# A change to a kernel

A Trainium2 kernel in raw Bass. Each change is traced through the code before it is run; then its result is given, and at the end why.

## The reference

~~~python
import numpy as np
import jax
import jax.numpy as jnp
def _softmax(x, axis=-1):
    return jax.nn.softmax(x, axis=axis)
def _gelu(x):
    return jax.nn.gelu(x, approximate=True)
def _silu(x):
    return jax.nn.silu(x)
def _sigmoid(x):
    return jax.nn.sigmoid(x)
def _layernorm(x, axis=-1, eps=1e-05):
    m = jnp.mean(x, axis=axis, keepdims=True)
    v = jnp.var(x, axis=axis, keepdims=True)
    return (x - m) / jnp.sqrt(v + eps)
def _scatter_add(tgt, idx, src, axis=0):
    return tgt.at[idx].add(src)
def _segment_sum(src, seg, n):
    return jax.ops.segment_sum(src, seg, n)
kernel_name = 'mk_adj_ffn_d1_adj_r2_e00a68'
def setup_inputs(seed: int=0):
    np.random.seed(seed)
    _w = jnp.asarray
    def _rec_inputs():
        import jax
        import jax.numpy as jnp
        _gk = jax.random.key(seed)
        x = -8.776e-05 + 1 * jax.random.normal(jax.random.fold_in(_gk, 1), (10000, 128), jnp.float32)
        _w = (1.0 + jnp.arange(10000, dtype=jnp.float32)) ** (-0.5)
        _w = _w / _w.mean()
        _pij = jnp.clip(0.0008 * _w[:, None] * _w[None, :], 0.0, 1.0)
        _a = jax.random.uniform(jax.random.fold_in(_gk, 2), (10000, 10000)) < _pij
        _a = jnp.logical_or(_a, jnp.eye(10000, dtype=bool))
        _af = _a.astype(jnp.float32)
        _af = _af * jax.random.uniform(jax.random.fold_in(_gk, 3), (10000, 10000), jnp.float32, 0.05, 1)
        adj = _af
        return (x, adj)
    x, adj = _rec_inputs()
    def _L0_gnn_setup():
        import jax, jax.numpy as jnp
        import numpy as np
        N_USER = 10000
        N_ITEM = 10000
        HID = 128
        key = jax.random.key(seed)
        k1, k2, k3, k4, k5, k6, k7 = jax.random.split(key, 7)
        scale = 1.0 / np.sqrt(HID)
        return {'user_feat': jax.random.normal(k1, (N_USER, HID), dtype=jnp.float32), 'item_feat': jax.random.normal(k2, (N_ITEM, HID), dtype=jnp.float32), 'adj': jax.random.uniform(k3, (N_USER, N_ITEM), dtype=jnp.float32), 'W_item': jax.random.uniform(k4, (HID, HID), dtype=jnp.float32, minval=-scale, maxval=scale), 'b_item': jax.random.uniform(k5, (HID,), dtype=jnp.float32, minval=-scale, maxval=scale), 'W_user': jax.random.uniform(k6, (HID, HID), dtype=jnp.float32, minval=-scale, maxval=scale), 'b_user': jax.random.uniform(k7, (HID,), dtype=jnp.float32, minval=-scale, maxval=scale)}
    _L0_gnn_all = _L0_gnn_setup()
    _L0_gnn_in = {k: v for k, v in _L0_gnn_all.items() if k in ('item_feat', 'W_item', 'b_item', 'W_user', 'b_user')}
    del _L0_gnn_all
    def _L0_ffn_setup():
        import math
        import jax, jax.numpy as jnp
        import numpy as np
        CAPACITY_FACTOR = 1.25
        key = jax.random.key(seed)
        ks = jax.random.split(key, 5)
        B, L, D, F, E = (8, 4096, 128, 512, 8)
        h = jax.random.normal(ks[0], (B, L, D), dtype=jnp.float32)
        gate_w = jax.random.normal(ks[1], (D, E), dtype=jnp.float32) * 0.02
        gate_b = jnp.zeros((E,), dtype=jnp.float32)
        w1 = jax.random.normal(ks[2], (E, D, F), dtype=jnp.float32) * (1.0 / math.sqrt(D))
        b1 = jnp.zeros((E, F), dtype=jnp.float32)
        w2 = jax.random.normal(ks[3], (E, F, D), dtype=jnp.float32) * (1.0 / math.sqrt(F))
        b2 = jnp.zeros((E, D), dtype=jnp.float32)
        return {'h': h, 'gate_w': gate_w, 'gate_b': gate_b, 'w1': w1, 'b1': b1, 'w2': w2, 'b2': b2}
    _L0_ffn_all = _L0_ffn_setup()
    _L0_ffn_in = {k: v for k, v in _L0_ffn_all.items() if k in ('gate_w', 'gate_b', 'w1', 'b1', 'w2', 'b2')}
    del _L0_ffn_all
    return {'x': x, 'adj': adj, 'L0_gnn_item_feat': _L0_gnn_in['item_feat'], 'L0_gnn_W_item': _L0_gnn_in['W_item'], 'L0_gnn_b_item': _L0_gnn_in['b_item'], 'L0_gnn_W_user': _L0_gnn_in['W_user'], 'L0_gnn_b_user': _L0_gnn_in['b_user'], 'L0_ffn_gate_w': _L0_ffn_in['gate_w'], 'L0_ffn_gate_b': _L0_ffn_in['gate_b'], 'L0_ffn_w1': _L0_ffn_in['w1'], 'L0_ffn_b1': _L0_ffn_in['b1'], 'L0_ffn_w2': _L0_ffn_in['w2'], 'L0_ffn_b2': _L0_ffn_in['b2']}
def reference(x, adj, L0_gnn_item_feat, L0_gnn_W_item, L0_gnn_b_item, L0_gnn_W_user, L0_gnn_b_user, L0_ffn_gate_w, L0_ffn_gate_b, L0_ffn_w1, L0_ffn_b1, L0_ffn_w2, L0_ffn_b2):
    import jax
    import jax.numpy as jnp
    def _L0_gnn_ref(user_feat, item_feat, adj, W_item, b_item, W_user, b_user):
        import jax, jax.numpy as jnp
        import numpy as np
        N_USER = 10000
        N_ITEM = 10000
        HID = 128
        h = item_feat @ W_item.T + b_item
        b = user_feat @ W_user.T + b_user
        return jax.nn.relu(adj @ h + b)
    def _L0_ffn_ref(h, gate_w, gate_b, w1, b1, w2, b2):
        import math
        import jax, jax.numpy as jnp
        import numpy as np
        CAPACITY_FACTOR = 1.25
        B, L, D = h.shape
        E = gate_w.shape[1]
        T = B * L
        C = max(1, math.ceil(CAPACITY_FACTOR * T / E))
        x = h.reshape(T, D)
        logits = x @ gate_w + gate_b
        probs = jax.nn.softmax(logits, axis=-1)
        idx = jnp.argmax(probs, axis=-1)
        prb = jnp.take_along_axis(probs, idx[:, None], axis=1)[:, 0]
        one_hot = jax.nn.one_hot(idx, E, dtype=jnp.float32)
        pos = (jnp.cumsum(one_hot, axis=0) * one_hot).sum(-1).astype(jnp.int32) - 1
        kept = pos < C
        pos_safe = jnp.where(kept, pos, C)
        buf = jnp.zeros((E, C, D), dtype=h.dtype).at[idx, pos_safe].set(x, mode='drop')
        hmid = jax.nn.relu(jnp.einsum('ecd,edf->ecf', buf, w1) + b1[:, None, :])
        ybuf = jnp.einsum('ecf,efd->ecd', hmid, w2) + b2[:, None, :]
        pos_g = jnp.minimum(pos, C - 1)
        y_tok = ybuf[idx, pos_g] * (prb * kept)[:, None]
        y = y_tok.reshape(B, L, D)
        y = jnp.nan_to_num(y, nan=0.0, posinf=10000.0, neginf=-10000.0)
        return y
    x = x + _L0_gnn_ref(_layernorm(x, axis=-1), L0_gnn_item_feat, adj, L0_gnn_W_item, L0_gnn_b_item, L0_gnn_W_user, L0_gnn_b_user)
    x = x + _L0_ffn_ref(_layernorm(x, axis=-1)[None], L0_ffn_gate_w, L0_ffn_gate_b, L0_ffn_w1, L0_ffn_b1, L0_ffn_w2, L0_ffn_b2)[0]
    return x
_drawn_inputs = setup_inputs
def setup_inputs(seed=0):
    import zlib
    import numpy as np
    out = dict(_drawn_inputs(seed))
    spreads = {'L0_ffn_gate_b': (0.0, 0.1), 'L0_ffn_b1': (0.0, 0.8), 'L0_ffn_b2': (0.0, 0.701)}
    factors = {}
    for name, (base, spread) in spreads.items():
        noise = np.random.default_rng([zlib.crc32(name.encode()), seed]).standard_normal(out[name].shape)
        drawn = base * np.exp(spread * noise) if base else spread * noise
        out[name] = jnp.asarray(drawn.astype(out[name].dtype))
    for name, factor in factors.items():
        out[name] = (out[name] * factor).astype(out[name].dtype)
    return out
~~~

## The kernel

This version passes the check below. Parts that the changes do not touch are left out, as marked.

~~~python
import concourse.bass as bass
from concourse import mybir
from contextlib import ExitStack
P = 128
T = 10000
N = 10000
D = 128
E = 8
F = 512
FC = F // P
C = 1563
EPS = 1e-5
U = 500
NB = T // U
TP = 125
TJ = U // TP
KT = N // P
REST = N - KT * P
CT = 2
FULL = KT // CT
CHUNKS = FULL + 1
PER_ROW = 26
# ... lines 23 to 25 left out
ROWS = 112
BLOCKS = 14
CP = ROWS * BLOCKS
GROUPS = [4, 4, 3, 3]
GFIRST = [0, 4, 8, 11]
G = len(GROUPS)
# ... lines 32 to 39 stand in the diff
def build(nc, adj_main, adj_rest, x, item_t, const, weights, w1, w2, out):
    f32, f32r, i32 = mybir.dt.float32, mybir.dt.float32r, mybir.dt.int32
    ALU, ACT, AX = mybir.AluOpType, mybir.ActivationFunctionType, mybir.AxisListType.X
    slots = nc.dram_tensor("slots", (E * CP, W), f32, kind="Internal").ap()
    x_v = x.rearrange("(u p j) d -> u p j d", p=TP, j=TJ)
    out_v = out.rearrange("(u p j) d -> u p j d", p=TP, j=TJ)
    slots_v = slots.rearrange("(e p b) w -> e p b w", e=E, p=ROWS)
    slots_b = slots.rearrange("(e p b) w -> e b p w", e=E, p=ROWS)
    y_all = nc.dram_tensor("y_all", (E, P, CP), f32, kind="Internal").ap()
    def wait_alone(engine, semaphore, value):
        if type(value) is not int:
            engine.compute_val(value)
        engine.wait_ge(consts_in, 32)
        engine.wait_ge(semaphore, value)
    def stream(ctx, cst, wgt):
        def sb(name, shape, dt=f32):
            return ctx.enter_context(nc.sbuf_tensor(name, shape, dt))
        def pb(name, shape):
            return ctx.enter_context(nc.psum_tensor(name, shape, f32))
        def sem(name):
            return ctx.enter_context(nc.semaphore(name))
        h_hi = sb("h_hi", [P, (KT + 1) * D], f32r)
        h_lo = sb("h_lo", [P, (KT + 1) * D], f32r)
        raw = [sb(f"raw{i}", [P, CT * U]) for i in range(RAW)]
        raw_rest = sb("raw_rest", [P, U])
# ... lines 65 to 71 stand in the diff
        st1 = sb("st1", [TP, TJ, 6])
        st2 = sb("st2", [TP, TJ, 6])
        mv1 = sb("mv1", [TP, TJ, 2])
        mv2 = sb("mv2", [TP, TJ, 2])
# ... lines 76 to 83 stand in the diff
        eps = sb("eps", [P, 1])
        logit = sb("logit", [TP, TJ, E])
        lmax = sb("lmax", [TP, TJ])
# ... lines 87 to 95 left out
        before = sb("before", [TP, TJ, E])
# ... lines 97 to 99 left out
        slot_i = sb("slot_i", [TP, TJ], i32)
        tok = sb("tok", [TP, TJ])
        most = sb("most", [TP, 1])
        most_i = sb("most_i", [TP, 1], i32)
# ... lines 104 to 106 left out
        ps_x2 = pb("ps_x2", [P, U])
        ps_l = pb("ps_l", [TP, 64])
        ps_h = [pb(f"ps_h{i}", [P, CT * D]) for i in range(2)]
        zeroed, filled, fill_set = sem("zeroed"), sem("filled"), sem("fill_set")
        raw_full = [sem(f"raw_full{i}") for i in range(RAW)]
        rest_full = sem("rest_full")
        itm_full = [sem(f"itm_full{i}") for i in range(4)]
        x_full = [sem(f"x_full{i}") for i in range(2)]
        hi_ready, lo_ready, chunk_done, user_added = sem("hi_ready"), sem("lo_ready"), sem("chunk_done"), sem("user_added")
        h_made, hhi_ready, hlo_ready = sem("h_made"), sem("hhi_ready"), sem("hlo_ready")
        st1_ready, mv1_ready, std1_ready, rstd1_ready = sem("st1_ready"), sem("mv1_ready"), sem("std1_ready"), sem("rstd1_ready")
        xn1_ready, xn1_turned, xn1t_ready = sem("xn1_ready"), sem("xn1_turned"), sem("xn1t_ready")
        relu_ready, relu_turned, x1_ready, x1_stored = sem("relu_ready"), sem("relu_turned"), sem("x1_ready"), sem("x1_stored")
        st2_ready, mv2_ready, std2_ready, rstd2_ready = sem("st2_ready"), sem("mv2_ready"), sem("std2_ready"), sem("rstd2_ready")
        xn2_ready, xn2_turned, xn2t_ready, logits_made = sem("xn2_ready"), sem("xn2_turned"), sem("xn2t_ready"), sem("logits_made")
        route = sem("route")
        shifted_ready, exp_ready, rowsum_ready, counts_made = sem("shifted_ready"), sem("exp_ready"), sem("rowsum_ready"), sem("counts_made")
        slots_ready, scattered = sem("slots_ready"), sem("scattered")
        most_ready = sem("most_ready")
        placed, summed, set_up = sem("placed"), sem("summed"), sem("set_up")
        ROUTE_STEPS = 16
        ident = cst[:, IDENT:IDENT + P]
        def blocks(e, body):
            body(0, 0)
            body(1, 1)
            with e.Fori(1, NB // 2) as i:
                body(i * 2, 0)
                body(i * 2 + 1, 1)
# ... lines 135 to 140 left out
        def _(sp):
# ... lines 142 to 147 left out
            def body(u, par):
                first = type(u) is int and u == 0
                if not (type(u) is int and u < 2):
                    sp.wait_ge(x1_ready, u - 1)
                sp.dma_start(xin[par][:], x_v[u]).then_inc(x_full[par], 16)
                for c in range(FULL):
                    if first:
                        load_item(c)
                    if not (first and c < RAW):
                        sp.wait_ge(lo_ready, u * CHUNKS + (c - RAW + 1))
                    row, at = c * CT // PER_ROW, c * CT % PER_ROW
                    sp.dma_start(raw[c % RAW][:], adj_main[u, row, :, at * U:(at + CT) * U]).then_inc(raw_full[c % RAW], 16)
                    if c == 10:
                        if first:
                            sp.wait_ge(zeroed, 1)
                        else:
                            sp.wait_ge(lo_ready, u * CHUNKS)
                        sp.dma_start(raw_rest[0:REST, :], adj_rest[u, :, :]).then_inc(rest_full, 16)
                    if c == 6 and not (type(u) is int and u < 2):
                        store_x1(u - 2)
# ... lines 168 to 174 stand in the diff
                most = sp.value_load(most_i[0:1, 0:1])
                with sp.If(most > C):
                    sp.dma_start(out_v[v], pay[:, :, 0:D]).then_inc(x1_stored, 16)
                with sp.Else():
                    sp.sem_inc(x1_stored, 16)
            blocks(sp, body)
# ... lines 181 to 187 left out
        def _(act):
            def h_high(c):
                act.wait_ge(h_made, c + 1)
                rows, n, at = (P, CT * D, c * CT * D) if c < FULL else (REST, D, KT * D)
                nc.scalar.activation(h_hi[0:rows, at:at + n], ps_h[c % 2][0:rows, 0:n], ACT.Copy).then_inc(hhi_ready, 1)
            def split_high(u, c):
# ... lines 194 to 198 left out
                if not (type(u) is int and u == 0 and c < SPLIT):
                    act.wait_ge(chunk_done, u * CHUNKS + (c - SPLIT + 1))
                nc.scalar.activation(a_hi[c % SPLIT][:, 0:tiles(c) * U], source(c), ACT.Copy).then_inc(hi_ready, 1)
            def relu(v, par):
                act.wait_ge(chunk_done, (v + 1) * CHUNKS)
                if not (type(v) is int and v == 0):
                    act.wait_ge(relu_turned, v)
                nc.scalar.activation(rt[:], acc[par][:], ACT.Relu, bias=wgt[:, BUSER:BUSER + 1]).then_inc(relu_ready, 1)
            def std_1(u):
                act.wait_ge(mv1_ready, u + 1)
                nc.scalar.activation(std1[:], mv1[:, :, 1], ACT.Sqrt, bias=eps[0:TP, :]).then_inc(std1_ready, 1)
            def std_2(v):
                act.wait_ge(mv2_ready, v + 1)
                nc.scalar.activation(std2[:], mv2[:, :, 1], ACT.Sqrt, bias=eps[0:TP, :]).then_inc(std2_ready, 1)
# ... lines 213 to 217 left out
            def copy_xn2t(v):
                act.wait_ge(xn2_turned, v + 1)
                if not (type(v) is int and v == 0):
                    act.wait_ge(logits_made, v)
                nc.scalar.activation(xn2t[:], ps_x2[:], ACT.Copy).then_inc(xn2t_ready, 1)
# ... lines 223 to 225 left out
            def body(u, par):
                first = type(u) is int and u == 0
                for c in range(CHUNKS):
                    split_high(u, c)
                    if first and c + 1 < CHUNKS:
                        h_high(c + 1)
                    if c == 3 and not first:
                        relu(u - 1, 1 - par)
                    if c == 13:
                        std_1(u)
                        if not first:
                            std_2(u - 1)
                    if c == 23:
                        copy_xn1t(u)
                    if c == 20 and not first:
                        copy_xn2t(u - 1)
                    if c == 26 and not first:
                        exp_(u - 1)
# ... lines 244 to 246 left out
            blocks(act, body)
# ... lines 248 to 252 left out
        def _(dve):
            nc.vector.memset(raw_rest[:], 0.0).then_inc(zeroed, 1)
            nc.vector.memset(eps[:], EPS)
            nc.vector.memset(carry[:], 0.0)
            nc.vector.memset(h_hi[:, KT * D:].bitcast(f32), 0.0)
# ... lines 258 to 264 stand in the diff
            def h_low(c):
                dve.wait_ge(hhi_ready, c + 1)
                rows, n, at = (P, CT * D, c * CT * D) if c < FULL else (REST, D, KT * D)
                nc.vector.tensor_tensor(h_lo[0:rows, at:at + n], ps_h[c % 2][0:rows, 0:n],
                                        h_hi[0:rows, at:at + n].bitcast(f32), ALU.subtract).then_inc(hlo_ready, 1)
# ... lines 270 to 274 left out
            def stats_1(u, par):
                dve.wait_ge(x_full[par], (u + (2 - par)) * 8)
                for j in range(TJ):
                    last = nc.vector.bn_stats(st1[:, j, :], xin[par][:, j, :])
                last.then_inc(st1_ready, 1)
                wait_alone(dve, st1_ready, u + 1)
                for j in range(TJ):
                    last = nc.vector.bn_aggr(mv1[:, j, :], st1[:, j, :])
                last.then_inc(mv1_ready, 1)
            def norm_1(u, par):
                dve.wait_ge(std1_ready, u + 1)
                nc.vector.reciprocal(rstd1[:], std1[:]).then_inc(rstd1_ready, 1)
                dve.wait_ge(rstd1_ready, u + 1)
                if not (type(u) is int and u == 0):
                    dve.wait_ge(xn1_turned, u)
                for j in range(TJ):
                    last = nc.vector.tensor_scalar(xn1[:, j, :], xin[par][:, j, :], mv1[:, j, 0:1], rstd1[:, j:j + 1],
                                                   ALU.subtract, ALU.mult)
                last.then_inc(xn1_ready, 1)
            def add_x1(v, par):
                dve.wait_ge(relu_turned, v + 1)
                if not (type(v) is int and v == 0):
                    dve.wait_ge(scattered, v * (16 * TJ))
                    dve.wait_ge(x1_stored, v * 16)
                nc.vector.tensor_tensor(pay[:, :, 0:D], ps_r[:], xin[par][:], ALU.add).then_inc(x1_ready, 1)
            def stats_2(v):
                dve.wait_ge(x1_ready, v + 1)
                for j in range(TJ):
                    last = nc.vector.bn_stats(st2[:, j, :], pay[:, j, 0:D])
                last.then_inc(st2_ready, 1)
                wait_alone(dve, st2_ready, v + 1)
                for j in range(TJ):
                    last = nc.vector.bn_aggr(mv2[:, j, :], st2[:, j, :])
# ... lines 308 to 320 stand in the diff
                return a.unsqueeze(2).to_broadcast([TP, TJ, E])
            steps = [0]
            def step(v, instruction):
# ... lines 324 to 333 left out
            def softmax(v):
                dve.wait_ge(exp_ready, v + 1)
                step(v, nc.vector.reduce_sum(esum[:], ex[:], AX))
                step(v, nc.vector.reciprocal(rsum[:], esum[:]))
                step(v, nc.vector.tensor_tensor(prob[:], ex[:], wide(rsum[:]), ALU.mult))
                step(v, nc.vector.reduce_max(pay[:, :, PROB], prob[:], AX))
            def choose(v):
                step(v, nc.vector.tensor_tensor(cand[:], prob[:], wide(pay[:, :, PROB]), ALU.is_equal))
                step(v, nc.vector.tensor_tensor(cand[:], cand[:], cst[0:TP, REV:REV + TJ * E].rearrange("p (j e) -> p j e", e=E), ALU.mult))
# ... lines 343 to 351 left out
            def address(v):
                nc.vector.tensor_tensor(carry[:], carry[:], ps_l[:, 40:40 + E], ALU.add)
                nc.vector.tensor_scalar(over[:], before[:], float(C), float(NOWHERE), ALU.is_ge, ALU.mult)
                step(v, nc.vector.tensor_tensor(where[:], before[:], cst[0:TP, EOFF:EOFF + TJ * E].rearrange("p (j e) -> p j e", e=E), ALU.add))
                step(v, nc.vector.tensor_tensor(where[:], where[:], over[:], ALU.add))
            def slots_of(v):
                nc.vector.tensor_copy(pay_i[:, :, TOKEN], tok[:])
                nc.vector.tensor_scalar(tok[:], tok[:], float(U), None, ALU.add)
                nc.vector.tensor_tensor(where[:], where[:], onehot[:], ALU.mult).then_inc(placed, 1)
# ... lines 361 to 367 left out
            def body(u, par):
                first = type(u) is int and u == 0
                for c in range(CHUNKS):
                    split_low(u, c)
                    if first and c + 1 < CHUNKS:
                        h_low(c + 1)
                    if c == 2:
                        stats_1(u, par)
                    if c == 17:
                        norm_1(u, par)
                    if not first:
                        if c == 8:
                            add_x1(u - 1, 1 - par)
                        if c == 10:
                            stats_2(u - 1)
                        if c == 15:
                            norm_2(u - 1)
                        if c == 24:
                            gate_shift(u - 1)
                        if c == 27:
                            softmax(u - 1)
                        if c == 28:
                            choose(u - 1)
                        if c == 29:
                            count_rows(u - 1)
                        if c == 32:
                            place(u - 1)
                        if c == 33:
                            address(u - 1)
                        if c == 34:
                            slots_of(u - 1)
# ... lines 399 to 411 left out
        def _(pe):
            def make_h(c):
# ... lines 414 to 417 left out
                for k in range(tiles(c)):
# ... lines 419 to 422 left out
                    last = nc.tensor.matmul(o, cst[:, ONES:ONES + rows], wgt[:, BITEM:BITEM + D], start=False, stop=True)
                last.then_inc(h_made, 1)
            def products(u, par, c):
                if type(u) is int and u == 0:
                    pe.wait_ge(hlo_ready, c + 1)
                pe.wait_ge(lo_ready, u * CHUNKS + (c + 1))
                if c == 0 and not (type(u) is int and u < 2):
                    pe.wait_ge(relu_ready, u - 1)
                for k in range(tiles(c)):
# ... lines 432 to 434 left out
                    nc.tensor.matmul(acc[par][:], wh, hi, start=(t == 0), stop=False)
                    nc.tensor.matmul(acc[par][:], wh, lo, start=False, stop=False)
                    last = nc.tensor.matmul(acc[par][:], wl, hi, start=False, stop=(t == KT))
                last.then_inc(chunk_done, 1)
            def user_part(u, par):
                pe.wait_ge(xn1t_ready, u + 1)
                nc.tensor.matmul(acc[par][:], wgt[:, WUT:WUT + D], xn1t[:], start=False, stop=False).then_inc(user_added, 1)
            def turn_xn1(u):
                pe.wait_ge(xn1_ready, u + 1)
                for j in range(TJ):
                    last = nc.tensor.transpose(ps_x1[:, j * TP:(j + 1) * TP], xn1[:, j, :], ident[0:TP, 0:TP])
                last.then_inc(xn1_turned, 1)
            def turn_relu(v):
                pe.wait_ge(relu_ready, v + 1)
                for j in range(TJ):
                    last = nc.tensor.transpose(ps_r[:, j, :], rt[:, j * TP:(j + 1) * TP], ident)
                last.then_inc(relu_turned, 1)
# ... lines 452 to 458 stand in the diff
                for j in range(TJ):
                    last = nc.tensor.matmul(ps_l[:, j * E:(j + 1) * E], xn2t[:, j * TP:(j + 1) * TP], wgt[:, GATEW:GATEW + E],
                                            start=True, stop=True)
                last.then_inc(logits_made, 1)
# ... lines 463 to 466 left out
            def body(u, par):
                first = type(u) is int and u == 0
                for c in range(CHUNKS):
                    if first and c + AHEAD < CHUNKS:
                        make_h(c + AHEAD)
                    products(u, par, c)
                    if c == 19:
                        turn_xn1(u)
                    if c == 26:
                        user_part(u, par)
                    if not first:
                        if c == 5:
                            turn_relu(u - 1)
                        if c == 17:
                            turn_xn2(u - 1)
                        if c == 21:
                            logits(u - 1)
                        if c == 30:
                            count(u - 1)
# ... lines 486 to 488 left out
            blocks(pe, body)
# ... lines 490 to 494 left out
        def _(pool):
            def scatter(v):
                wait_alone(pool, slots_ready, v + 1)
                for j in range(TJ):
                    nc.gpsimd.indirect_dma_start(slots, bass.IndirectOffsetOnAxis(ap=slot_i[:, j:j + 1], axis=0),
                                                 pay[:, j, :], None, bounds_check=E * CP - 1,
                                                 oob_is_err=False).then_inc(scattered, 16)
            pool.wait_ge(filled, 16 * E)
            with pool.Fori(0, NB) as v:
                scatter(v)
            pool.wait_ge(scattered, 16 * TJ * NB)
    def experts(ctx, cst, wgt):
        def sb(name, shape, dt=f32):
            return ctx.enter_context(nc.sbuf_tensor(name, shape, dt))
        def pb(name, shape):
            return ctx.enter_context(nc.psum_tensor(name, shape, f32))
        def sem(name):
            return ctx.enter_context(nc.semaphore(name))
        GC = max(GROUPS) * ROWS
        w1r = [w1r_0, sb("w1r1", [P, F])]
        w2r = [w2r_0, sb("w2r1", [P, FC, D])]
        w1h = [sb(f"w1h{i}", [P, F], f32r) for i in range(2)]
# ... lines 517 to 563 stand in the diff
            if g + lead < G:
                do(e, q, g + lead)
            elif not (type(e) is int and e == E - 1):
                do(e + 1, 1 - q, g + lead - G)
        def behind(e, q, g, lag, do):
            if g >= lag:
                do(e, q, g - lag)
            elif not (type(e) is int and e == 0):
                do(e - 1, 1 - q, g - lag + G)
        def finish(e, q, g, do):
            if type(e) is int and e == E - 1 and g > 0:
# ... lines 575 to 583 left out
        def _(sp):
            def load_w(e, q):
                if at(e, 2):
# ... lines 587 to 615 stand in the diff
            for b in range(2):
                sp.wait_ge(y_stored[b], 16 * E * G // 2)
        @block.scalar
        def _(act):
            def w_high(e, q):
                if not (type(e) is int and e == 0):
                    act.wait_ge(w_full[q], of(e, q) * 2 - (1 - q) * 32)
                if at(e, 2):
                    act.wait_ge(down_made, e * G - G)
                nc.scalar.activation(w1h[q][:], w1r[q][:], ACT.Copy)
                nc.scalar.activation(w2h[q][:], w2r[q][:], ACT.Copy).then_inc(whi_ready, 1)
            def x_high(e, q, g):
                c0, n = cols(g)
                act.wait_ge(x_turned, e * G + (g + 1))
                if at(e, 2):
                    act.wait_ge(up_made, e * (G * FC) - G * FC)
                nc.scalar.activation(xh[q][:, c0:c0 + n], ps_x[:, 0:n], ACT.Copy).then_inc(xh_ready, 1)
            def relu(e, q, g):
                _, n = cols(g)
                if not (type(e) is int and e == 0 and g < 2):
                    act.wait_ge(hl_ready, e * G + (g - 1))
                for f in range(FC):
                    wait_alone(act, up_made, e * (G * FC) + (g * FC + f + 1))
                    nc.scalar.activation(hr[g % 2][:, f, 0:n], ps_1[f][:, 0:n], ACT.Relu,
                                         bias=b1_of(e, f)).then_inc(relu_done, 1)
            def y_out(e, q, g):
                _, n = cols(g)
                wait_alone(act, down_made, e * G + (g + 1))
                if not (type(e) is int and e == 0 and g < 2):
                    wait_alone(act, y_turned, e * G + (g - 1))
                    wait_alone(act, y_stored[g % 2], (e * 2 + g // 2) * 16)
                nc.scalar.activation(yt[g % 2][:, 0:n], ps_y[:, 0:n], ACT.Identity,
                                     bias=b2_of(e), accum_out=sum_of(e, g)).then_inc(yt_ready, 1)
            def b1_of(e, f):
                o = e * FC + (B1 + f)
                return wgt[:, o:o + 1] if type(e) is int else wgt[:, bass.ds(o, 1)]
# ... lines 652 to 668 stand in the diff
            def body(e, q):
# ... lines 670 to 685 stand in the diff
        @block.vector
        def _(dve):
            def w_low(e, q):
                dve.wait_ge(whi_ready, e + 1)
                nc.vector.tensor_tensor(w1l[q][:], w1r[q][:], w1h[q][:].bitcast(f32), ALU.subtract)
                nc.vector.tensor_tensor(w2l[q][:], w2r[q][:], w2h[q][:].bitcast(f32), ALU.subtract).then_inc(wlo_ready, 1)
            def x_low(e, q, g):
                c0, n = cols(g)
                dve.wait_ge(xh_ready, e * G + (g + 1))
                nc.vector.tensor_tensor(xl[q][:, c0:c0 + n], ps_x[:, 0:n], xh[q][:, c0:c0 + n].bitcast(f32),
                                        ALU.subtract).then_inc(xl_ready, 1)
            def split_h(e, g):
# ... lines 698 to 700 left out
                if at(e, 1):
                    dve.wait_ge(down_made, e * G + (g + 1 - G))
                nc.vector.tensor_copy(hh[g][:], hr[b][:, :, 0:n]).then_inc(hh_ready, 1)
# ... lines 704 to 735 stand in the diff
                    if soon:
                        finish(e, q, g, result)
                    split_h(e, g)
# ... lines 739 to 748 stand in the diff
            for g in range(G - DOWN_LAG, G):
                result(E - 1, 1, g)
            dve.wait_ge(yt_ready, E * G)
            nc.vector.tensor_scalar(yzero[:], ysum[:], 0.0, None, ALU.mult).then_inc(flagging, 1)
# ... lines 753 to 755 left out
            nc.vector.reduce_sum(ybads[:], ybad[:], AX).then_inc(flagging, 1)
            dve.wait_ge(bad_counted, 1)
            nc.vector.tensor_copy(not_finite[:], ps_x[0:1, 0:1]).then_inc(flagging, 1)
# ... lines 759 to 769 stand in the diff
                c0, n = cols(g)
                if g == 0:
                    pe.wait_ge(wlo_ready, e + 1)
                pe.wait_ge(xl_ready, e * G + (g + 1))
                for f in range(FC):
                    if not (type(e) is int and e == 0 and g == 0):
# ... lines 776 to 781 left out
            def down(e, q, g):
                _, n = cols(g)
                pe.wait_ge(hl_ready, e * G + (g + 1))
                if not (type(e) is int and e == 0 and g == 0):
                    pe.wait_ge(yt_ready, e * G + g)
                for f in range(FC):
# ... lines 788 to 791 left out
                    last = nc.tensor.matmul(o, w2l[q][:, f, :], hi, start=False, stop=(f == FC - 1))
                last.then_inc(down_made, 1)
            def turn_y(e, q, g):
                b = g % 2
                pe.wait_ge(yt_ready, e * G + (g + 1))
                if not (type(e) is int and e == 0 and g < 2):
                    pe.wait_ge(res_ready, e * G + (g - 1))
                for k in range(GROUPS[g]):
                    last = nc.tensor.transpose(ps_o[b][:, k, :], yt[b][:, k * ROWS:(k + 1) * ROWS], ident)
                last.then_inc(y_turned, 1)
            def body(e, q):
                for g in range(G):
                    up(e, q, g)
                    ahead(e, q, g, LEAD, turn_x)
                    behind(e, q, g, DOWN_LAG, down)
                    finish(e, q, g, turn_y)
            for g in range(LEAD):
                turn_x(0, 0, g)
            each(pe, body)
# ... lines 811 to 814 left out
            nc.tensor.matmul(ps_x[0:1, 0:1], ybads[:], cst[:, ONES:ONES + 1], start=True, stop=True).then_inc(bad_counted, 1)
        @block.gpsimd
        def _(pool):
# ... lines 818 to 825 stand in the diff
                    finish(e, q, g, write)
            each(pool, body)
            for g in range(G - DOWN_LAG, G):
                write(E - 1, 1, g)
            for g in range(G):
                pool.wait_ge(written[g], E * 16 * GROUPS[g])
    def guard(ctx, cst):
        def sb(name, shape, dt=f32):
            return ctx.enter_context(nc.sbuf_tensor(name, shape, dt))
        yb = sb("yb", [P, ROWS])
        row = sb("row", [ROWS, W])
        y = sb("y", [ROWS, D])
        above = sb("above", [ROWS, D])
        below = sb("below", [ROWS, D])
        less = sb("less", [ROWS, D])
        finite = sb("finite", [ROWS, D], i32)
        fixed = sb("fixed", [ROWS, D])
        ps = ctx.enter_context(nc.psum_tensor("ps", [ROWS, D], f32))
# ... lines 844 to 846 left out
        def every(engine, body):
            flag = engine.value_load(not_finite[0:1, 0:1])
            with engine.If(flag > 0):
                with engine.Fori(0, E) as e:
                    with engine.Fori(0, BLOCKS) as b:
                        body(e, b, e * BLOCKS + (b + 1))
        block = ctx.enter_context(nc.Block())
        @block.sync
        def _(sp):
            def body(e, b, k):
                sp.wait_ge(block_free, k)
                sp.dma_start(yb[:], y_all[e, :, bass.ds(b * ROWS, ROWS)]).then_inc(loaded, 16)
                sp.dma_start(row[:], slots_b[e, b]).then_inc(loaded, 16)
            every(sp, body)
        @block.tensor
        def _(pe):
            def body(e, b, k):
                pe.wait_ge(loaded, k * 32)
                nc.tensor.transpose(ps[:], yb[:], cst[:, IDENT:IDENT + P]).then_inc(turned, 1)
            every(pe, body)
        @block.vector
        def _(dve):
            def body(e, b, k):
                def step(i, instruction):
                    instruction.then_inc(guarding, 1)
                    wait_alone(dve, guarding, k * STEPS + (i - STEPS))
                wait_alone(dve, turned, k)
                step(1, nc.vector.tensor_scalar(y[:], ps[:], row[:, PROB:PROB + 1], None, ALU.mult))
                nc.vector.tensor_scalar(above[:], y[:], 0.0, 1e4, ALU.is_gt, ALU.mult)
                nc.vector.tensor_scalar(below[:], y[:], 0.0, 1e4, ALU.is_lt, ALU.mult)
                step(2, nc.vector.tensor_tensor(less[:], y[:], y[:], ALU.subtract))
                nc.vector.tensor_scalar(finite[:], less[:], 0.0, None, ALU.is_equal)
                step(3, nc.vector.tensor_tensor(fixed[:], above[:], below[:], ALU.subtract))
                step(4, nc.vector.copy_predicated(fixed[:], finite[:], y[:]))
                step(5, nc.vector.tensor_tensor(fixed[:], fixed[:], row[:, 0:D], ALU.add))
            every(dve, body)
        @block.gpsimd
        def _(pool):
            pool.sem_inc(block_free, 1)
            def body(e, b, k):
                wait_alone(pool, guarding, k * STEPS)
                nc.gpsimd.indirect_dma_start(out, bass.IndirectOffsetOnAxis(ap=row[:].bitcast(i32)[:, TOKEN:TOKEN + 1], axis=0),
                                             fixed[:], None, bounds_check=T - 1, oob_is_err=False).then_inc(rewritten, 16)
                wait_alone(pool, rewritten, k * 16)
                pool.sem_inc(block_free, 1)
            every(pool, body)
    with ExitStack() as ctx:
# ... lines 894 to 898 left out
        cst = ctx.enter_context(nc.sbuf_tensor("cst", [P, CONST_W], f32))
        wgt = ctx.enter_context(nc.sbuf_tensor("wgt", [P, WEIGHT_W], f32))
# ... lines 901 to 946 left out
~~~

## The check

Each version is built for the chip and then run in the instruction-level simulator with its race detector on. The run must end, and the outputs must be finite and agree with the reference within bounds. A version can fail by a data race, a semaphore race, a deadlock, NaN or inf, wrong values, a read of memory that it has not written, or a refusal by the build. The simulator fills memory that was never written with NaN and refuses most reads of bytes that still belong to an earlier tile.

## Change 1, to the kernel above

~~~diff
--- before.py
+++ after.py
@@ -32,8 +32,8 @@
 LEAD = 2
 DOWN_LAG = 2
 STORE_LAG = 3
-W = 132
-MEAN, RSTD, PROB, TOKEN = 128, 129, 130, 131
+PROB, TOKEN, XN, W = 128, 129, 130, 258
+NATS = 3
 NOWHERE = 1 << 20
 IDENT, TRI, ONES, REV, EOFF, TOK0, CONST_W = 0, 128, 256, 384, 416, 448, 452
 WIT, WUT, BITEM, ITREST, GATEW, GATEB, BUSER, B1, B2, WEIGHT_W = 0, 128, 256, 384, 400, 408, 440, 441, 473, 481
@@ -65,7 +65,7 @@
         a_hi = [sb(f"a_hi{i}", [P, CT * U], f32r) for i in range(SPLIT)]
         a_lo = [sb(f"a_lo{i}", [P, CT * U], f32r) for i in range(SPLIT)]
         itm = [sb(f"itm{i}", [P, CT * P]) for i in range(4)]
-        fill = sb("fill", [ROWS, W])
+        fill = sb("fill", [ROWS, W - D])
         xin = [sb(f"xin{i}", [TP, TJ, D]) for i in range(2)]
         pay = sb("pay", [TP, TJ, W])
         pay_i = pay[:].bitcast(i32)
@@ -76,8 +76,8 @@
         std1 = sb("std1", [TP, TJ])
         std2 = sb("std2", [TP, TJ])
         rstd1 = sb("rstd1", [TP, TJ])
+        rstd2 = sb("rstd2", [TP, TJ])
         xn1 = sb("xn1", [TP, TJ, D])
-        xn2 = sb("xn2", [TP, TJ, D])
         xn1t = sb("xn1t", [P, U])
         xn2t = sb("xn2t", [P, U])
         rt = sb("rt", [P, U])
@@ -168,7 +168,7 @@
                     if first and c % 4 == 3 and c // 4 < E:
                         if c == 3:
                             sp.wait_ge(fill_set, 2)
-                        sp.dma_start(slots_v[c // 4], fill[:].unsqueeze(1).to_broadcast([ROWS, BLOCKS, W])).then_inc(filled, 16)
+                        sp.dma_start(slots_v[c // 4, :, :, D:W], fill[:].unsqueeze(1).to_broadcast([ROWS, BLOCKS, W - D])).then_inc(filled, 16)
             def store_x1(v):
                 wait_alone(sp, most_ready, v + 1)
                 sp.wait_ge(consts_in, 32)
@@ -258,7 +258,7 @@
             nc.vector.memset(h_lo[:, KT * D:].bitcast(f32), 0.0).then_inc(set_up, 1)
             nc.vector.memset(fill[:], 0.0).then_inc(fill_set, 1)
             dve.wait_ge(fill_set, 1)
-            nc.vector.memset(fill[:, TOKEN:TOKEN + 1].bitcast(i32), NOWHERE).then_inc(fill_set, 1)
+            nc.vector.memset(fill[:, TOKEN - D:TOKEN - D + 1].bitcast(i32), NOWHERE).then_inc(fill_set, 1)
             dve.wait_ge(consts_in, 32)
             nc.vector.tensor_copy(tok[:], cst[0:TP, TOK0:TOK0 + TJ])
             dve.wait_ge(set_up, 1)
@@ -308,13 +308,12 @@
                 last.then_inc(mv2_ready, 1)
             def norm_2(v):
                 dve.wait_ge(std2_ready, v + 1)
-                nc.vector.tensor_copy(pay[:, :, MEAN], mv2[:, :, 0])
-                nc.vector.reciprocal(pay[:, :, RSTD], std2[:]).then_inc(rstd2_ready, 1)
+                nc.vector.reciprocal(rstd2[:], std2[:]).then_inc(rstd2_ready, 1)
                 dve.wait_ge(rstd2_ready, v + 1)
                 if not (type(v) is int and v == 0):
                     dve.wait_ge(xn2_turned, v)
                 for j in range(TJ):
-                    last = nc.vector.tensor_scalar(xn2[:, j, :], pay[:, j, 0:D], mv2[:, j, 0:1], pay[:, j, RSTD:RSTD + 1],
+                    last = nc.vector.tensor_scalar(pay[:, j, XN:W], pay[:, j, 0:D], mv2[:, j, 0:1], rstd2[:, j:j + 1],
                                                    ALU.subtract, ALU.mult)
                 last.then_inc(xn2_ready, 1)
             def wide(a):
@@ -452,7 +451,7 @@
             def turn_xn2(v):
                 pe.wait_ge(xn2_ready, v + 1)
                 for j in range(TJ):
-                    last = nc.tensor.transpose(ps_x2[:, j * TP:(j + 1) * TP], xn2[:, j, :], ident[0:TP, 0:TP])
+                    last = nc.tensor.transpose(ps_x2[:, j * TP:(j + 1) * TP], pay[:, j, XN:W], ident[0:TP, 0:TP])
                 last.then_inc(xn2_turned, 1)
             def logits(v):
                 pe.wait_ge(xn2t_ready, v + 1)
@@ -517,47 +516,41 @@
         w1l = [sb(f"w1l{i}", [P, F], f32r) for i in range(2)]
         w2h = [sb(f"w2h{i}", [P, FC, D], f32r) for i in range(2)]
         w2l = [sb(f"w2l{i}", [P, FC, D], f32r) for i in range(2)]
-        natx = [sb(f"natx{i}", [ROWS, BLOCKS, W]) for i in range(2)]
-        natr = [sb(f"natr{i}", [ROWS, BLOCKS, W]) for i in range(2)]
-        xs = [sb(f"xs{i}", [ROWS, BLOCKS, D]) for i in range(2)]
+        nat = [sb(f"nat{i}", [ROWS, BLOCKS, W]) for i in range(NATS)]
         xh = [sb(f"xh{i}", [P, CP], f32r) for i in range(2)]
         xl = [sb(f"xl{i}", [P, CP], f32r) for i in range(2)]
         hr = [sb(f"hr{i}", [P, FC, GC]) for i in range(2)]
         hh = [sb(f"hh{i}", [P, FC, n * ROWS], f32r) for i, n in enumerate(GROUPS)]
         hl = [sb(f"hl{i}", [P, FC, n * ROWS], f32r) for i, n in enumerate(GROUPS)]
         yt = [sb(f"yt{i}", [P, GC]) for i in range(2)]
-        shift = [sb(f"shift{i}", [ROWS, BLOCKS]) for i in range(2)]
         ysum = sb("ysum", [P, E * G])
         yzero = sb("yzero", [P, E * G])
         ybad = sb("ybad", [P, E * G])
         ybads = sb("ybads", [P, 1])
-        res = [sb(f"res{i}", [ROWS, n, D]) for i, n in enumerate(GROUPS)]
         ps_1 = [pb(f"ps_1{i}", [P, GC]) for i in range(FC)]
         ps_x = pb("ps_x", [P, GC])
         ps_y = pb("ps_y", [P, GC])
         ps_o = [pb(f"ps_o{i}", [ROWS, 4, D]) for i in range(2)]
         w_full = [sem(f"w_full{i}") for i in range(2)]
-        natx_full = [sem(f"natx_full{i}") for i in range(2)]
-        natx_first = sem("natx_first")
-        natr_full = [sem(f"natr_full{i}") for i in range(2)]
-        whi_ready, wlo_ready, xs_ready, x_turned = sem("whi_ready"), sem("wlo_ready"), sem("xs_ready"), sem("x_turned")
+        nat_full = [sem(f"nat_full{i}") for i in range(NATS)]
+        nat_first = sem("nat_first")
+        whi_ready, wlo_ready, x_turned = sem("whi_ready"), sem("wlo_ready"), sem("x_turned")
         xh_ready, xl_ready, up_made, relu_done = sem("xh_ready"), sem("xl_ready"), sem("up_made"), sem("relu_done")
         hh_ready, hl_ready, down_made, yt_ready = sem("hh_ready"), sem("hl_ready"), sem("down_made"), sem("yt_ready")
-        y_turned, res_ready, shift_ready = sem("y_turned"), sem("res_ready"), sem("shift_ready")
+        y_turned, res_ready = sem("y_turned"), sem("res_ready")
         y_stored = [sem(f"y_stored{i}") for i in range(2)]
         flagging, bad_counted = sem("flagging"), sem("bad_counted")
         written = [sem(f"written{i}") for i in range(G)]
         ident = cst[:, IDENT:IDENT + P]
         def each(e, body):
-            body(0, 0)
-            with e.Fori(0, (E - 2) // 2) as i:
-                body(i * 2 + 1, 1)
-                body(i * 2 + 2, 0)
-            body(E - 1, 1)
+            for n in range(E):
+                body(n, n % 2)
         def at(n, least):
             return not (type(n) is int and n < least)
         def of(e, par):
-            return (e // 2 + 1) * 16 if type(e) is int else (e + (2 - par)) * 8
+            return (e // 2 + 1) * 16
+        def landed(e):
+            return (e // NATS + 1) * 16
         def cols(g):
             return GFIRST[g] * ROWS, GROUPS[g] * ROWS
         def ahead(e, q, g, lead, do):
@@ -587,29 +580,23 @@
                     sp.wait_ge(wlo_ready, e - 1)
                 sp.dma_start(w1r[q][:], w1[e]).then_inc(w_full[q], 16)
                 sp.dma_start(w2r[q][:], w2[e].rearrange("(f p) d -> p f d", p=P)).then_inc(w_full[q], 16)
-            def load_x(e, q):
-                if at(e, 2):
-                    sp.wait_ge(xs_ready, e * G - G)
-                sp.dma_start(natx[q][:], slots_v[e]).then_inc(natx_full[q], 16)
-            def load_r(e, q):
-                if at(e, 2):
+            def load_x(e):
+                if at(e, NATS):
                     for g in range(G):
-                        wait_alone(sp, written[g], (e - 1) * (16 * GROUPS[g]))
-                sp.dma_start(natr[q][:], slots_v[e]).then_inc(natr_full[q], 16)
+                        sp.wait_ge(written[g], (e - NATS + 1) * (16 * GROUPS[g]))
+                sp.dma_start(nat[e % NATS][:], slots_v[e]).then_inc(nat_full[e % NATS], 16)
             def store_y(e, q, g):
                 c0, n = cols(g)
                 sp.wait_ge(yt_ready, e * G + (g + 1))
                 sp.dma_start(y_all[e, :, c0:c0 + n], yt[g % 2][:, 0:n]).then_inc(y_stored[g % 2], 16)
             def body(e, q):
                 if not (type(e) is int and e == E - 1):
-                    load_x(e + 1, 1 - q)
+                    load_x(e + 1)
                     load_w(e + 1, 1 - q)
                 for g in range(G):
                     behind(e, q, g, STORE_LAG, store_y)
-                    if g == 1:
-                        load_r(e, q)
-            sp.dma_start(natx[0][:, 0:GROUPS[0], :], slots_v[0, :, 0:GROUPS[0], :]).then_inc(natx_first, 16)
-            sp.dma_start(natx[0][:, GROUPS[0]:, :], slots_v[0, :, GROUPS[0]:, :]).then_inc(natx_full[0], 16)
+            sp.dma_start(nat[0][:, 0:GROUPS[0], :], slots_v[0, :, 0:GROUPS[0], :]).then_inc(nat_first, 16)
+            sp.dma_start(nat[0][:, GROUPS[0]:, :], slots_v[0, :, GROUPS[0]:, :]).then_inc(nat_full[0], 16)
             each(sp, body)
             for g in range(G - STORE_LAG, G):
                 store_y(E - 1, 1, g)
@@ -652,17 +639,6 @@
             def sum_of(e, g):
                 o = e * G + g
                 return ysum[:, o:o + 1] if type(e) is int else ysum[:, bass.ds(o, 1)]
-            def normalise(e, q, g):
-                if type(e) is int and e == 0 and g < 2:
-                    act.wait_ge(shift_ready, g + 1)
-                if g == 0 and at(e, 1):
-                    act.wait_ge(shift_ready, e + 2)
-                    if at(e, 2):
-                        act.wait_ge(x_turned, e * G - G)
-                for k in range(GFIRST[g], GFIRST[g] + GROUPS[g]):
-                    last = nc.scalar.activation(xs[q][:, k, :], natx[q][:, k, 0:D], ACT.Identity,
-                                                scale=natx[q][:, k, RSTD:RSTD + 1], bias=shift[q][:, k:k + 1])
-                last.then_inc(xs_ready, 1)
             def b2_of(e):
                 o = e + B2
                 return wgt[:, o:o + 1] if type(e) is int else wgt[:, bass.ds(o, 1)]
@@ -670,16 +646,12 @@
                 for g in range(G):
                     relu(e, q, g)
                     ahead(e, q, g, LEAD, x_high)
-                    ahead(e, q, g, LEAD + 1, normalise)
                     behind(e, q, g, DOWN_LAG, y_out)
                     if g == 1 and not (type(e) is int and e == E - 1):
                         w_high(e + 1, 1 - q)
             w_high(0, 0)
             for g in range(LEAD):
-                normalise(0, 0, g)
-            for g in range(LEAD):
                 x_high(0, 0, g)
-            normalise(0, 0, LEAD)
             each(act, body)
             for g in range(G - DOWN_LAG, G):
                 y_out(E - 1, 1, g)
@@ -704,32 +676,22 @@
                 dve.wait_ge(hh_ready, e * G + (g + 1))
                 nc.vector.tensor_tensor(hl[g][:], hr[b][:, :, 0:n], hh[g][:].bitcast(f32),
                                         ALU.subtract).then_inc(hl_ready, 1)
-            def shifts(e, q):
-                dve.wait_ge(natx_full[q], of(e, q))
-                if at(e, 2):
-                    dve.wait_ge(xs_ready, e * G - G)
-                shifts_of(q, 0, BLOCKS)
-            def shifts_of(q, b0, b1):
-                nc.vector.scalar_tensor_tensor(out=shift[q][:, b0:b1], in0=natx[q][:, b0:b1, MEAN], scalar=-1.0,
-                                               in1=natx[q][:, b0:b1, RSTD], op0=ALU.mult, op1=ALU.mult).then_inc(shift_ready, 1)
             def result(e, q, g):
                 b = g % 2
                 if g == 0:
-                    dve.wait_ge(natr_full[q], of(e, q))
+                    dve.wait_ge(nat_full[e % NATS], landed(e))
+                    if e == 0:
+                        dve.wait_ge(nat_first, 16)
                 dve.wait_ge(y_turned, e * G + (g + 1))
-                if at(e, 1):
-                    dve.wait_ge(written[g], e * (16 * GROUPS[g]))
                 for k in range(GROUPS[g]):
-                    row = natr[q][:, GFIRST[g] + k, :]
-                    last = nc.vector.scalar_tensor_tensor(out=res[g][:, k, :], in0=ps_o[b][:, k, :], scalar=row[:, PROB:PROB + 1],
+                    row = nat[e % NATS][:, GFIRST[g] + k, :]
+                    last = nc.vector.scalar_tensor_tensor(out=row[:, 0:D], in0=ps_o[b][:, k, :], scalar=row[:, PROB:PROB + 1],
                                                           in1=row[:, 0:D], op0=ALU.mult, op1=ALU.add)
                 last.then_inc(res_ready, 1)
             def body(e, q):
                 others = not (type(e) is int and e == E - 1)
                 for g in range(G):
                     ahead(e, q, g, LEAD, x_low)
-                    if g == 0 and others:
-                        shifts(e + 1, 1 - q)
                     if g == 2 and others:
                         w_low(e + 1, 1 - q)
                     soon = type(e) is int and e == E - 1 and g > 1
@@ -739,10 +701,6 @@
                     if not soon:
                         finish(e, q, g, result)
             w_low(0, 0)
-            dve.wait_ge(natx_first, 16)
-            shifts_of(0, 0, GROUPS[0])
-            dve.wait_ge(natx_full[0], 16)
-            shifts_of(0, GROUPS[0], BLOCKS)
             for g in range(LEAD):
                 x_low(0, 0, g)
             each(dve, body)
@@ -759,11 +717,13 @@
         @block.tensor
         def _(pe):
             def turn_x(e, q, g):
-                pe.wait_ge(xs_ready, e * G + (g + 1))
-                if not (type(e) is int and e == 0 and g == 0):
+                if e == 0 and g == 0:
+                    pe.wait_ge(nat_first, 16)
+                else:
+                    pe.wait_ge(nat_full[e % NATS], landed(e))
                     pe.wait_ge(xl_ready, e * G + g)
                 for k in range(GROUPS[g]):
-                    last = nc.tensor.transpose(ps_x[:, k * ROWS:(k + 1) * ROWS], xs[q][:, GFIRST[g] + k, :],
+                    last = nc.tensor.transpose(ps_x[:, k * ROWS:(k + 1) * ROWS], nat[e % NATS][:, GFIRST[g] + k, XN:W],
                                                ident[0:ROWS, 0:ROWS])
                 last.then_inc(x_turned, 1)
             def up(e, q, g):
@@ -818,8 +778,9 @@
             def write(e, q, g):
                 wait_alone(pool, res_ready, e * G + (g + 1))
                 for k in range(GROUPS[g]):
-                    token = natr[q][:].bitcast(i32)[:, GFIRST[g] + k, TOKEN:TOKEN + 1]
-                    nc.gpsimd.indirect_dma_start(out, bass.IndirectOffsetOnAxis(ap=token, axis=0), res[g][:, k, :], None,
+                    row = nat[e % NATS][:, GFIRST[g] + k, :]
+                    token = row.bitcast(i32)[:, TOKEN:TOKEN + 1]
+                    nc.gpsimd.indirect_dma_start(out, bass.IndirectOffsetOnAxis(ap=token, axis=0), row[:, 0:D], None,
                                                  bounds_check=T - 1, oob_is_err=False).then_inc(written[g], 16)
             def body(e, q):
                 for g in range(G):
~~~

### Trace

1. The hunks in order.
   - Constants: W goes from 132 to 258, PROB/TOKEN/XN become 128/129/130, and NATS is 3.
   - Stream: `fill` shrinks to [112, 130]; `rstd2` is added and `xn2` removed. The fill DMA writes only columns D:W of `slots`. The TOKEN memset shifts by D.
   - `norm_2` writes `pay[:, j, XN:W]`, and `turn_xn2` reads it.
   - Experts buffers: `natx`, `natr`, `xs`, `shift` and `res` are replaced by `nat[3]`. Semaphores `nat_full[3]` and `nat_first` replace the natx/natr ones; `xs_ready` and `shift_ready` go. `each` is unrolled.
   - sp: one `load_x` gated by `written[g]`; `load_r` goes.
   - act loses `normalise`. dve loses `shifts` and, in `result`, the wait on `written[g]`.
   - pe transposes from `nat`. pool scatters from `nat` rows.

2. Space. Removed per partition: natx and natr 4·14·132·4 = 29568, xs 14336, res 7168, shift 112. Added: 3·14·258·4 = 43344. The experts phase shrinks. In stream, pay grows by 2016 and xn2 frees 2048. Space is not the problem.

3. Fill. `fill[:, TOKEN - D:TOKEN - D + 1]` is column 1, landing at slot column 129 = TOKEN. PROB and XN get 0. Both DMA sides are [112, 14, 130], so the shapes agree.

4. `pay[:, j, XN:W]` is 128 columns. Does `norm_2(v)` overwrite it while scatter v-1 reads? `add_x1(v)`, earlier on the Vector engine, holds `dve.wait_ge(scattered, v * (16 * TJ))`, and `dve.wait_ge(xn2_turned, v)` guards the transpose. `rstd2` is written, then waited for through `rstd2_ready`. The scatter follows `slots_ready`, downstream of the transposed logits, so XN has landed. Closed.

5. Empty slots: columns 0:D of `slots` are no longer filled. With 8·1568 = 12544 slots and at most 10000 tokens, some rows keep NaN there. `nat` loads whole rows, and `result` computes ps_o·0 + NaN on them. Does it reach `out`? Their token is NOWHERE = 1<<20, above `bounds_check=T - 1`, with `oob_is_err=False`, so the row is dropped. The PE reads only XN:W, which is filled, so ysum stays finite. The outputs do not see the NaN; whether a transient NaN in `nat` is refused is not shown. A risk remains here.

6. `nat` arrival. `landed(e)` gives 16 for e = 0..2, 32 for 3..5 and 48 for 6..7. Expert 0 splits its load: `nat_first` 16 and `nat_full[0]` 16. `turn_x(0,0,0)` waits for nat_first and later groups for nat_full; `result` waits for both. The load of expert 3 into slot 0 waits for the writes of expert 0, which depend on `result`, hence on `turn_y`, behind `turn_x` on the PE. The values agree.

7. ps_x after removal of `xs_ready`: `pe.wait_ge(xl_ready, e * G + g)` still guards reuse. In `result`, output and in1 are the same columns at the same step, with one PSUM input; the operands are legal. `row.bitcast(i32)` keeps the element size.

8. Deadlock? `load_x(e+1)`, at the top of sp's body e, waits for the writes of e-2. By then sp has issued all stores of e-2 (body e-1, g = 0..2) and store (e-1, 0). Nothing printed makes those writes depend on a later sp instruction. No cycle is visible; the tail of `finish` is left out.

9. Removed wait. Formerly `result(e, g)` had `dve.wait_ge(written[g], e * (16 * GROUPS[g]))`, so expert e's increments of `written[g]` could be issued only after all of e-1's had landed. Now pool does `wait_alone(pool, res_ready, ...)`, issues GROUPS[g] indirect DMAs with `.then_inc(written[g], 16)`, and waits for `written` only at the end.

10. Numbers for `load_x(3)`: sp waits `written[0] >= (3 - 3 + 1) * 64 = 64`, meant to be expert 0's four DMAs. Could expert 1's group 0 add to `written[0]` first? write(1, 0) needs `res_ready` 5, reached through `y_turned` 5 and `yt_ready` 5.
   - `y_out(1, 0)` waits for `y_stored[0]` at 32, i.e. stores (0,0) and (0,2). Both are issued in sp's bodies 0 and 1, before `load_x(3)` at the top of body 2.
   - `result(1, 0)` waits only for `nat_full[1]` and `y_turned`.

   None of these waits for expert 0's writes to land. Both experts' increments can be outstanding together.

11. Does some other chain order it? `y_out(1, 3)` waits for store (1,1), issued in sp's body 2 after `load_x(3)`, so group 3 is ordered. Groups 0, 1 and 2 are not: `y_out(1, 2)` needs only store (1,0), at body 1 g = 3. Does sharing Pool's queue order the increments? The Trainium skill on DMA says completions on up to 16 engines are independent, and that two DMAs in flight sharing one semaphore can pass a wait before the earlier has landed. So expert 1's early engine increments can fill up 64 while an expert 0 DMA still reads `nat[0]`, which `load_x(3)` then overwrites. The question stays open, and it is a fault.

12. The same recurs for `load_x(4)` at 128 with expert 2's writes, and so on to `load_x(7)`. The final pool wait uses the complete total and is sound. `y_stored` keeps its discipline: `y_out` waits for the previous store of its parity.

13. Weighing. The unfilled x columns yield transient NaN rows which the bounds check drops, a lesser risk of E or G. The `written[g]` wait can be met by different experts' increments, a property of the ordering rather than of one timing, so the race detector should report it. The data race on `nat` is its consequence. The forecast is a semaphore race on `written`, at sp's `load_x(3)`.

Verdict before the run: it fails with a semaphore race (chance of passing: 20 in 100).

### Result

The version produced NaN or inf.

~~~text
NonfiniteError: slots has 26624 nan elements, 23.034330011074196%
~~~

## Trying a fix

Step 5: 26624 / 128 = 208 empty rows lack columns `0:D`; 23.034% makes the read 115584 = 112 · 4 · 258 elements, `nat[0]`'s first load. A full-width fill supplies them. Steps 9 to 11 find the second fault, `written[g]` shared unordered; `result` gets its wait back.

~~~diff
--- before.py
+++ after.py
@@ -66,5 +66,5 @@
         a_lo = [sb(f"a_lo{i}", [P, CT * U], f32r) for i in range(SPLIT)]
         itm = [sb(f"itm{i}", [P, CT * P]) for i in range(4)]
-        fill = sb("fill", [ROWS, W - D])
+        fill = sb("fill", [ROWS, W])
         xin = [sb(f"xin{i}", [TP, TJ, D]) for i in range(2)]
         pay = sb("pay", [TP, TJ, W])
@@ -169,5 +169,5 @@
                         if c == 3:
                             sp.wait_ge(fill_set, 2)
-                        sp.dma_start(slots_v[c // 4, :, :, D:W], fill[:].unsqueeze(1).to_broadcast([ROWS, BLOCKS, W - D])).then_inc(filled, 16)
+                        sp.dma_start(slots_v[c // 4], fill[:].unsqueeze(1).to_broadcast([ROWS, BLOCKS, W])).then_inc(filled, 16)
             def store_x1(v):
                 wait_alone(sp, most_ready, v + 1)
@@ -259,5 +259,5 @@
             nc.vector.memset(fill[:], 0.0).then_inc(fill_set, 1)
             dve.wait_ge(fill_set, 1)
-            nc.vector.memset(fill[:, TOKEN - D:TOKEN - D + 1].bitcast(i32), NOWHERE).then_inc(fill_set, 1)
+            nc.vector.memset(fill[:, TOKEN:TOKEN + 1].bitcast(i32), NOWHERE).then_inc(fill_set, 1)
             dve.wait_ge(consts_in, 32)
             nc.vector.tensor_copy(tok[:], cst[0:TP, TOK0:TOK0 + TJ])
@@ -684,4 +684,6 @@
                         dve.wait_ge(nat_first, 16)
                 dve.wait_ge(y_turned, e * G + (g + 1))
+                if at(e, 1):
+                    dve.wait_ge(written[g], e * (16 * GROUPS[g]))
                 for k in range(GROUPS[g]):
                     row = nat[e % NATS][:, GFIRST[g] + k, :]
~~~

Every column of every slot row is now written before the scatters, so the loads find no NaN. `fill` takes 512 more bytes per partition; the left-out buffer counts make the total uncertain, though likely within room. The restored wait orders expert e's `written[g]` increments after those of e - 1, and Pool issues those without needing a later result, so no deadlock is visible. A pass is likely; left-out lines that rest on the old layout are the risk. Chance of passing: 82 in 100.

The patched version passed the check.

The run confirms that the full fill and the restored wait pass together; neither was tested alone, the patched version was not run on a chip, and no run reported a race on `written`. The patch cures the refusal and, by the code, the shared count. It gives up the fill narrowing and the overlap of `result` with the previous expert's same-group writes. Semaphores per group and `nat` slot would likely keep that overlap.

## Why change 1 failed

The deciding rule is the checker's: memory never written is NaN, and a load of it fails, even if no output uses the values. Before the change the fill covered whole slot rows, so every load found defined bytes.

By the printed code a chip's output would not suffer from the unwritten columns. `turn_x` takes `XN:W`, which is filled, and the garbage that `result` makes of empty rows is dropped by the bounds check. So the full-width fill only satisfies the check; no output needs the added bytes. On a chip this is not run.

The trace in hindsight. Step 5 reached the place, since it says that `nat` loads whole rows, but it followed the NaN to `out` and left open whether the load is refused. The check lists "a read of memory that it has not written" among its failures, and the first load in `experts` already reads those columns. Step 13 therefore ranked a certain failure below one that cannot arise before `load_x(3)`. The count 12544 against 10000, which step 5 wrote, made the NaN certain.

The fault of steps 9 to 11 was not run, because this version stopped earlier. Its waits recount correctly, and the Trainium skill's DMA page supports it with its warning about two DMAs in flight on one semaphore. An increment that a wait did not count is safe if it is ordered after the wait or after the increments counted. For `load_x(3)`, those of expert 1 in groups 0 to 2 are ordered after neither; the restored wait orders them after the ones counted. This rests on the code, not on a run.

To carry over. When a change narrows an initial fill of a DRAM buffer, compare the columns filled with the columns of every later load, and count the rows that nothing else writes. Under this checker a load of unwritten bytes fails even if the values are later dropped.
